# PSUM bank choice for the last selected table, split of the early feature slots, and order of the last block's PE work in the DLRM tower kernel

A Trainium2 kernel in raw Bass, reviewed for correctness before it was run.

## The reference

~~~python
import numpy as np
import jax
import jax.numpy as jnp
def _softmax(x, axis=-1):
    return jax.nn.softmax(x, axis=axis)
def _gelu(x):
    return jax.nn.gelu(x, approximate=True)
def _silu(x):
    return jax.nn.silu(x)
def _sigmoid(x):
    return jax.nn.sigmoid(x)
def _layernorm(x, axis=-1, eps=1e-05):
    m = jnp.mean(x, axis=axis, keepdims=True)
    v = jnp.var(x, axis=axis, keepdims=True)
    return (x - m) / jnp.sqrt(v + eps)
def _scatter_add(tgt, idx, src, axis=0):
    return tgt.at[idx].add(src)
def _segment_sum(src, seg, n):
    return jax.ops.segment_sum(src, seg, n)
kernel_name = 'mk_dlrm_tower_d1_rec_r8_3512b1'
def setup_inputs(seed: int=0):
    np.random.seed(seed)
    _w = jnp.asarray
    def _rec_inputs():
        import jax
        import jax.numpy as jnp
        _tk = jax.random.key(seed)
        ids = jnp.stack([jax.random.randint(jax.random.fold_in(_tk, 200 + f), (512,), 0, v, jnp.int32) for f, v in enumerate([125000, 1250, 1000, 12500, 12500, 1250, 1000, 1000, 1000, 1250, 1000, 1000, 1250, 1250, 1000, 1250, 12500, 12500, 1000, 1000, 12500, 1250, 1250, 1000, 1250, 1000])], axis=1)
        tbl_0 = 0.05 * jax.random.normal(jax.random.fold_in(_tk, 500 + 0), (125000, 128), jnp.float32)
        tbl_1 = 0.05 * jax.random.normal(jax.random.fold_in(_tk, 500 + 1), (1250, 128), jnp.float32)
        tbl_2 = 0.05 * jax.random.normal(jax.random.fold_in(_tk, 500 + 2), (1000, 128), jnp.float32)
        tbl_3 = 0.05 * jax.random.normal(jax.random.fold_in(_tk, 500 + 3), (12500, 128), jnp.float32)
        tbl_4 = 0.05 * jax.random.normal(jax.random.fold_in(_tk, 500 + 4), (12500, 128), jnp.float32)
        tbl_5 = 0.05 * jax.random.normal(jax.random.fold_in(_tk, 500 + 5), (1250, 128), jnp.float32)
        tbl_6 = 0.05 * jax.random.normal(jax.random.fold_in(_tk, 500 + 6), (1000, 128), jnp.float32)
        tbl_7 = 0.05 * jax.random.normal(jax.random.fold_in(_tk, 500 + 7), (1000, 128), jnp.float32)
        tbl_8 = 0.05 * jax.random.normal(jax.random.fold_in(_tk, 500 + 8), (1000, 128), jnp.float32)
        tbl_9 = 0.05 * jax.random.normal(jax.random.fold_in(_tk, 500 + 9), (1250, 128), jnp.float32)
        tbl_10 = 0.05 * jax.random.normal(jax.random.fold_in(_tk, 500 + 10), (1000, 128), jnp.float32)
        tbl_11 = 0.05 * jax.random.normal(jax.random.fold_in(_tk, 500 + 11), (1000, 128), jnp.float32)
        tbl_12 = 0.05 * jax.random.normal(jax.random.fold_in(_tk, 500 + 12), (1250, 128), jnp.float32)
        tbl_13 = 0.05 * jax.random.normal(jax.random.fold_in(_tk, 500 + 13), (1250, 128), jnp.float32)
        tbl_14 = 0.05 * jax.random.normal(jax.random.fold_in(_tk, 500 + 14), (1000, 128), jnp.float32)
        tbl_15 = 0.05 * jax.random.normal(jax.random.fold_in(_tk, 500 + 15), (1250, 128), jnp.float32)
        tbl_16 = 0.05 * jax.random.normal(jax.random.fold_in(_tk, 500 + 16), (12500, 128), jnp.float32)
        tbl_17 = 0.05 * jax.random.normal(jax.random.fold_in(_tk, 500 + 17), (12500, 128), jnp.float32)
        tbl_18 = 0.05 * jax.random.normal(jax.random.fold_in(_tk, 500 + 18), (1000, 128), jnp.float32)
        tbl_19 = 0.05 * jax.random.normal(jax.random.fold_in(_tk, 500 + 19), (1000, 128), jnp.float32)
        tbl_20 = 0.05 * jax.random.normal(jax.random.fold_in(_tk, 500 + 20), (12500, 128), jnp.float32)
        tbl_21 = 0.05 * jax.random.normal(jax.random.fold_in(_tk, 500 + 21), (1250, 128), jnp.float32)
        tbl_22 = 0.05 * jax.random.normal(jax.random.fold_in(_tk, 500 + 22), (1250, 128), jnp.float32)
        tbl_23 = 0.05 * jax.random.normal(jax.random.fold_in(_tk, 500 + 23), (1000, 128), jnp.float32)
        tbl_24 = 0.05 * jax.random.normal(jax.random.fold_in(_tk, 500 + 24), (1250, 128), jnp.float32)
        tbl_25 = 0.05 * jax.random.normal(jax.random.fold_in(_tk, 500 + 25), (1000, 128), jnp.float32)
        _rk = jax.random.fold_in(_tk, 7)
        r_dense_features = -0.000292821 + 1.00034 * jax.random.normal(jax.random.fold_in(_rk, 101), (512, 128), jnp.float32)
        W_top1 = 0.0405887 * jax.random.normal(jax.random.fold_in(_tk, 801), (607, 512), jnp.float32)
        W_top2 = 0.0441942 * jax.random.normal(jax.random.fold_in(_tk, 802), (512, 256), jnp.float32)
        W_top3 = 0.0625 * jax.random.normal(jax.random.fold_in(_tk, 803), (256, 1), jnp.float32)
        b_top1 = jnp.zeros((512,), jnp.float32)
        b_top2 = jnp.zeros((256,), jnp.float32)
        return (r_dense_features, ids, tbl_0, tbl_1, tbl_2, tbl_3, tbl_4, tbl_5, tbl_6, tbl_7, tbl_8, tbl_9, tbl_10, tbl_11, tbl_12, tbl_13, tbl_14, tbl_15, tbl_16, tbl_17, tbl_18, tbl_19, tbl_20, tbl_21, tbl_22, tbl_23, tbl_24, tbl_25, W_top1, b_top1, W_top2, b_top2, W_top3)
    r_dense_features, ids, tbl_0, tbl_1, tbl_2, tbl_3, tbl_4, tbl_5, tbl_6, tbl_7, tbl_8, tbl_9, tbl_10, tbl_11, tbl_12, tbl_13, tbl_14, tbl_15, tbl_16, tbl_17, tbl_18, tbl_19, tbl_20, tbl_21, tbl_22, tbl_23, tbl_24, tbl_25, W_top1, b_top1, W_top2, b_top2, W_top3 = _rec_inputs()
    def _L0_rec_setup():
        import jax, jax.numpy as jnp
        import numpy as np
        F = 26
        _TRIU_I, _TRIU_J = np.triu_indices(F + 1, k=1)
        key = jax.random.key(seed)
        k1, k2 = jax.random.split(key)
        B, D = (4096, 128)
        dense_features = jax.random.normal(k1, (B, D), dtype=jnp.float32)
        sparse_features = jax.random.normal(k2, (B, F, D), dtype=jnp.float32)
        return {'dense_features': dense_features, 'sparse_features': sparse_features}
    _L0_rec_all = _L0_rec_setup()
    _L0_rec_in = {k: v for k, v in _L0_rec_all.items() if k in ()}
    del _L0_rec_all
    return {'r_dense_features': r_dense_features, 'ids': ids, 'tbl_0': tbl_0, 'tbl_1': tbl_1, 'tbl_2': tbl_2, 'tbl_3': tbl_3, 'tbl_4': tbl_4, 'tbl_5': tbl_5, 'tbl_6': tbl_6, 'tbl_7': tbl_7, 'tbl_8': tbl_8, 'tbl_9': tbl_9, 'tbl_10': tbl_10, 'tbl_11': tbl_11, 'tbl_12': tbl_12, 'tbl_13': tbl_13, 'tbl_14': tbl_14, 'tbl_15': tbl_15, 'tbl_16': tbl_16, 'tbl_17': tbl_17, 'tbl_18': tbl_18, 'tbl_19': tbl_19, 'tbl_20': tbl_20, 'tbl_21': tbl_21, 'tbl_22': tbl_22, 'tbl_23': tbl_23, 'tbl_24': tbl_24, 'tbl_25': tbl_25, 'W_top1': W_top1, 'b_top1': b_top1, 'W_top2': W_top2, 'b_top2': b_top2, 'W_top3': W_top3}
def reference(r_dense_features, ids, tbl_0, tbl_1, tbl_2, tbl_3, tbl_4, tbl_5, tbl_6, tbl_7, tbl_8, tbl_9, tbl_10, tbl_11, tbl_12, tbl_13, tbl_14, tbl_15, tbl_16, tbl_17, tbl_18, tbl_19, tbl_20, tbl_21, tbl_22, tbl_23, tbl_24, tbl_25, W_top1, b_top1, W_top2, b_top2, W_top3):
    import jax
    import jax.numpy as jnp
    def _L0_rec_ref(dense_features, sparse_features):
        import jax, jax.numpy as jnp
        import numpy as np
        F = 26
        _TRIU_I, _TRIU_J = np.triu_indices(F + 1, k=1)
        combined = jnp.concatenate([dense_features[:, None, :], sparse_features], axis=1)
        interactions = jnp.einsum('bfd,bgd->bfg', combined, combined)
        interactions_flat = interactions[:, _TRIU_I, _TRIU_J]
        return jnp.concatenate([dense_features, interactions_flat], axis=1)
    e = jnp.stack([tbl_0[ids[:, 0]], tbl_1[ids[:, 1]], tbl_2[ids[:, 2]], tbl_3[ids[:, 3]], tbl_4[ids[:, 4]], tbl_5[ids[:, 5]], tbl_6[ids[:, 6]], tbl_7[ids[:, 7]], tbl_8[ids[:, 8]], tbl_9[ids[:, 9]], tbl_10[ids[:, 10]], tbl_11[ids[:, 11]], tbl_12[ids[:, 12]], tbl_13[ids[:, 13]], tbl_14[ids[:, 14]], tbl_15[ids[:, 15]], tbl_16[ids[:, 16]], tbl_17[ids[:, 17]], tbl_18[ids[:, 18]], tbl_19[ids[:, 19]], tbl_20[ids[:, 20]], tbl_21[ids[:, 21]], tbl_22[ids[:, 22]], tbl_23[ids[:, 23]], tbl_24[ids[:, 24]], tbl_25[ids[:, 25]]], axis=1)
    z = _L0_rec_ref(r_dense_features, e)
    z = z.reshape(z.shape[0], -1)
    h = jnp.concatenate([z, r_dense_features], axis=1)
    h = jnp.maximum(h @ W_top1 + b_top1, 0.0)
    h = jnp.maximum(h @ W_top2 + b_top2, 0.0)
    y = h @ W_top3
    return y
_drawn_inputs = setup_inputs
def setup_inputs(seed=0):
    import zlib
    import numpy as np
    out = dict(_drawn_inputs(seed))
    spreads = {'b_top1': (0.0, 0.1), 'b_top2': (0.0, 0.1)}
    factors = {}
    for name, (base, spread) in spreads.items():
        noise = np.random.default_rng([zlib.crc32(name.encode()), seed]).standard_normal(out[name].shape)
        drawn = base * np.exp(spread * noise) if base else spread * noise
        out[name] = jnp.asarray(drawn.astype(out[name].dtype))
    for name, factor in factors.items():
        out[name] = (out[name] * factor).astype(out[name].dtype)
    return out
~~~

## The kernel before

This version passed the check below.

~~~python
from contextlib import ExitStack
import concourse.bass as bass
from concourse import mybir
F32 = mybir.dt.float32
F32R = mybir.dt.float32r
I32 = mybir.dt.int32
ALU = mybir.AluOpType
ACT = mybir.ActivationFunctionType
P = 128
D = 128
BATCH = 512
BLOCKS = BATCH // P
TABLES = 26
SLOTS = TABLES + 1
PAD = 32
Q = 4
LOW = 3
CHUNKS = (SLOTS - LOW) // Q
assert CHUNKS * Q == SLOTS - LOW and SLOTS + LOW - 1 <= PAD
GCOLS = SLOTS
HID1, HID2 = 512, 256
NC1 = HID1 // P
SELECTED = (2, 6, 7, 8, 10, 11)
GATHERED = tuple(t for t in range(TABLES) if t not in SELECTED)
SEL = len(SELECTED)
EARLY = SEL + 1
SEL_ROWS = 1024
KSEL = SEL_ROWS // P
K_DVE = [KSEL - 1 - i % 2 for i in range(SEL)]
NG = len(GATHERED)
QUARTERS = 4
QS = P // QUARTERS
PER_TILE = QS // Q
TILES = QUARTERS
PER_DMA = P // QS
REST = NG % PER_DMA
def gather_plan():
    whole = NG - REST
    plan = []
    for quarter in range(QUARTERS):
        s = quarter * QS
        gathers = []
        if quarter == 0 and REST % 2:
            gathers.append((NG - 1, 1, s, P))
        if quarter % 2 == 0 and REST >= 2:
            gathers.append((whole, 2, s, 2 * QS))
        gathers += [(t, PER_DMA, s, QS) for t in range(0, whole, PER_DMA)]
        first = (len(gathers) + 1) // 2
        plan += [gathers[:first], gathers[first:]]
    return plan
def merged(gathers):
    out = []
    for m, (t, n, s, ns) in enumerate(gathers):
        if out and out[-1][3:] == (n, s, ns) and out[-1][2] + n * out[-1][1] == t:
            out[-1] = (out[-1][0], out[-1][1] + 1, *out[-1][2:])
        else:
            out.append((m, 1, t, n, s, ns))
    return out
PLAN = gather_plan()
NGRP = len(PLAN)
assert NGRP == 2 * QUARTERS and max(map(len, PLAN)) <= 4
HALF_GRPS = QUARTERS
GATHERS = sum(len(group) for group in PLAN)
FIRST_GATHER = [sum(len(group) for group in PLAN[:i]) for i in range(NGRP)]
def build(nc, numbers_d, sel_ids_d, ident_d, dense_t_d, sel_tbl_d, tables_d,
          w1_pairs_d, w1_dense_d, b1_d, w2_d, b2_d, w3_d, y_d):
    ctx = ExitStack()
    with ctx:
        def sb(name, shape, dt=F32):
            return ctx.enter_context(nc.sbuf_tensor(name, shape, dt))
        def ps(name, shape):
            return ctx.enter_context(nc.psum_tensor(name, shape, F32))
        def sem(name):
            return ctx.enter_context(nc.semaphore(name))
        numbers = sb("numbers", [P, 2 * BLOCKS * GATHERS + KSEL], I32)
        ids = numbers[:, 0:BLOCKS * GATHERS]
        base = numbers[:, BLOCKS * GATHERS:2 * BLOCKS * GATHERS]
        row_number = numbers[:, 2 * BLOCKS * GATHERS:]
        idx = sb("idx", [P, BLOCKS * GATHERS], I32)
        sel_ids = sb("sel_ids", [P, SEL, BATCH], I32)
        row_id = sb("row_id", [P, KSEL])
        ident = sb("ident", [P, P])
        sel_tbl = [sb(f"sel_tbl{i}", [P, KSEL, D]) for i in range(SEL)]
        tbl_hi = [sb(f"tbl_hi{i}", [P, KSEL, D], F32R) for i in range(2)]
        tbl_lo = [sb(f"tbl_lo{i}", [P, KSEL, D], F32R) for i in range(2)]
        onehot = [sb(f"onehot{i}", [P, KSEL, BATCH], F32R) for i in range(2)]
        early = sb("early", [P, EARLY, BATCH])
        rows = sb("rows", [P, GATHERS, D])
        feat_t = sb("feat_t", [P, P, PAD])
        pairs = sb("pairs", [P, CHUNKS, P])
        w1_pairs = sb("w1_pairs", [P, CHUNKS, HID1])
        w1_dense2 = sb("w1_dense2", [P, 2, HID1])
        w1_dense = sb("w1_dense", [P, HID1])
        b1 = sb("b1", [P, NC1])
        w2 = sb("w2", [P, NC1, HID2])
        b2 = sb("b2", [P, HID2])
        w3 = sb("w3", [P, HID2])
        hid1_t = sb("hid1_t", [P, NC1, P])
        hid2 = sb("hid2", [P, HID2])
        hid2_w3 = sb("hid2_w3", [P, HID2])
        distance = sb("distance", [P, BATCH])
        y = sb("y", [P, BLOCKS])
        ps_tr = [ps(f"ps_tr{i}", [P, 4, P]) for i in range(2)]
        ps_gram = [ps(f"ps_gram{i}", [P, 2, 512]) for i in range(2)]
        ps_l1 = [ps(f"ps_l1{i}", [P, 2, 256]) for i in range(2)]
        ps_sel = [ps_gram[i // 2][:, i % 2, :] for i in range(4)]
        ps_l2 = ps_gram[1][:, 0, 0:HID2]
        numbers_in = sem("numbers_in")
        idx_ready = sem("idx_ready")
        row_id_set = sem("row_id_set")
        sel_ids_in = [sem(f"sel_ids_in{i}") for i in range(SEL)]
        sel_tbl_in = [sem(f"sel_tbl_in{i}") for i in range(SEL)]
        ident_in = sem("ident_in")
        dense_in = sem("dense_in")
        w1_dense_in = sem("w1_dense_in")
        w1_in = sem("w1_in")
        w2_in = sem("w2_in")
        b1_in = sem("b1_in")
        w3_in = sem("w3_in")
        rows_in = [sem(f"rows_in{i}") for i in range(NGRP)]
        low_slots = sem("low_slots")
        pairs_zero = sem("pairs_zero")
        below_dve = sem("below_dve")
        below_act = sem("below_act")
        hid2_biased = sem("hid2_biased")
        distance_done = sem("distance_done")
        w1_dense_sum = sem("w1_dense_sum")
        hi_done = sem("hi_done")
        lo_done = sem("lo_done")
        onehot_dve = sem("onehot_dve")
        onehot_act = sem("onehot_act")
        sel_done = sem("sel_done")
        early_psum = sem("early_psum")
        early_feat = sem("early_feat")
        tr_done = sem("tr_done")
        feat_dve = sem("feat_dve")
        feat_act = sem("feat_act")
        gram_done = sem("gram_done")
        pairs_dve = sem("pairs_dve")
        pairs_act = sem("pairs_act")
        l1_done = sem("l1_done")
        hid1_act = sem("hid1_act")
        hid1_dve = sem("hid1_dve")
        l2_done = sem("l2_done")
        y_done = sem("y_done")
        out_done = sem("out_done")
        block = ctx.enter_context(nc.Block())
        def pairs_out(engine, copy, tile, quads, below, below_count):
            src = ps_gram[tile % 2][:, :, 0:PER_TILE // 2 * Q * GCOLS].rearrange(
                "p h (n j g) -> p h n j g", n=PER_TILE // 2, j=Q)
            own = src[:, :, :, :, LOW:SLOTS].rearrange("p h n j (k q) -> p h n j k q", q=Q)
            dst = pairs[:, :, tile * QS:(tile + 1) * QS].rearrange("p k (h n j) -> p h n j k", h=2, j=Q)
            for j in quads:
                last = copy(dst[96:128, :, :, j, CHUNKS - 2:CHUNKS], src[32 * j:32 * j + 32, :, :, j, 0:2])
            last.then_inc(below, 1)
            for q in range(Q):
                if q == Q - 1:
                    engine.wait_ge(below, below_count)
                for j in quads:
                    last = copy(dst[32 * q:32 * q + SLOTS, :, :, j, :],
                                own[32 * j:32 * j + SLOTS, :, :, j, :, q])
            return last
        @block.sync
        def _(sp):
            sp.dma_start(numbers[:], numbers_d).then_inc(numbers_in, 16)
            for i in range(SEL):
                sp.dma_start(sel_tbl[i][:], sel_tbl_d[i]).then_inc(sel_tbl_in[i], 16)
                sp.dma_start(sel_ids[:, i, :], sel_ids_d[i, :].partition_broadcast(P)).then_inc(sel_ids_in[i], 16)
            sp.dma_start(early[:, 0, :], dense_t_d).then_inc(dense_in, 16)
            sp.dma_start(ident[:], ident_d).then_inc(ident_in, 16)
            sp.dma_start(w1_dense2[:], w1_dense_d).then_inc(w1_dense_in, 16)
            sp.dma_start(w1_pairs[:], w1_pairs_d).then_inc(w1_in, 16)
            sp.dma_start(b1[:], b1_d).then_inc(b1_in, 16)
            sp.dma_start(w2[:], w2_d).then_inc(w2_in, 16)
            sp.dma_start(b2[:], b2_d.partition_broadcast(P)).then_inc(w3_in, 16)
            sp.dma_start(w3[:], w3_d.partition_broadcast(P)).then_inc(w3_in, 16)
            sp.wait_ge(y_done, BLOCKS)
            sp.dma_start(y_d, y[:]).then_inc(out_done, 16)
            sp.wait_ge(out_done, 16)
        def feat_out(copy, i):
            for m, count, t0, n, s0, ns in merged(PLAN[i]):
                g = EARLY + t0
                last = copy(feat_t[:, s0:s0 + ns, g:g + n * count].rearrange("d s f -> d f s"),
                            ps_tr[i % 2][:, m:m + count, :].rearrange("d m (f s) -> d (m f) s", f=n))
            return last
        @block.gpsimd
        def _(pool):
            pool.wait_ge(numbers_in, 16)
            nc.gpsimd.tensor_tensor(idx[:], ids, base, ALU.add).then_inc(idx_ready, 1)
            pool.wait_ge(idx_ready, 1)
            for c in range(BLOCKS):
                for i, gathers in enumerate(PLAN):
                    if c >= 1:
                        pool.wait_ge(tr_done, (c - 1) * NGRP + i + 1)
                    for n in range(FIRST_GATHER[i], FIRST_GATHER[i] + len(gathers)):
                        col = c * GATHERS + n
                        pool.indirect_dma_start(
                            out=rows[:, n, :], out_offset=None, in_=tables_d,
                            in_offset=bass.IndirectOffsetOnAxis(ap=idx[:, col:col + 1], axis=0),
                        ).then_inc(rows_in[i], 16)
        @block.tensor
        def _(pe):
            def transposes(c, i):
                quarter = i // 2
                pe.wait_ge(rows_in[i], (c + 1) * (16 * len(PLAN[i])))
                if i % 2 == 0:
                    pe.wait_ge(feat_dve, c * HALF_GRPS + (1 + quarter))
                elif quarter >= 1:
                    pe.wait_ge(feat_act, c * HALF_GRPS + quarter)
                for m in range(len(PLAN[i])):
                    last = nc.tensor.transpose(ps_tr[i % 2][:, m, :], rows[:, FIRST_GATHER[i] + m, :], ident[:])
                last.then_inc(tr_done, 1)
            def quarter_transposes(c, quarter):
                transposes(c, 2 * quarter)
                transposes(c, 2 * quarter + 1)
            def gram(c, tile):
                pe.wait_ge(feat_dve, c * HALF_GRPS + (tile + 2))
                pe.wait_ge(feat_act, c * HALF_GRPS + (tile + 1))
                if tile == 0:
                    pe.wait_ge(early_feat, c + 1)
                    pe.wait_ge(low_slots, c + 1)
                if tile >= 2:
                    pe.wait_ge(pairs_dve, c * TILES + (tile - 1))
                    pe.wait_ge(pairs_act, c * TILES + (tile - 1))
                for n in range(PER_TILE):
                    s = tile * QS + n * Q
                    half, m = divmod(n, PER_TILE // 2)
                    last = nc.tensor.matmul(
                        ps_gram[tile % 2][:, half, m * Q * GCOLS:(m + 1) * Q * GCOLS],
                        feat_t[:, s:s + Q, :].rearrange("d s f -> d (s f)"),
                        feat_t[:, s:s + Q, 0:GCOLS], start=True, stop=True)
                last.then_inc(gram_done, 1)
            def hidden1_dense(c):
                for h in range(NC1):
                    nc.tensor.matmul(ps_l1[h // 2][:, h % 2, 0:P], w1_dense[:, h * P:(h + 1) * P],
                                     early[:, 0, bass.ts(c, P)], start=(h % 2 == 0), stop=False,
                                     skip_group_check=True)
            def hidden1_pairs(c):
                pe.wait_ge(pairs_dve, (c + 1) * TILES)
                pe.wait_ge(pairs_act, (c + 1) * TILES)
                for h in range(NC1):
                    for k in range(CHUNKS):
                        last = nc.tensor.matmul(ps_l1[h // 2][:, h % 2, 0:P], w1_pairs[:, k, h * P:(h + 1) * P],
                                                pairs[:, k, :], start=False, stop=(k == CHUNKS - 1),
                                                skip_group_check=True)
                    if h % 2 == 1:
                        last.then_inc(l1_done, 1)
            def hidden2(c):
                for h in range(NC1):
                    if h == 0:
                        pe.wait_ge(hid1_act, c + 1)
                    if h == 2:
                        pe.wait_ge(hid1_dve, c + 1)
                    last = nc.tensor.matmul(ps_l2, hid1_t[:, h, :], w2[:, h, :], start=(h == 0), stop=(h == NC1 - 1))
                last.then_inc(l2_done, 1)
            for i in range(SEL):
                if i == SEL - 2:
                    pe.wait_ge(ident_in, 16)
                    quarter_transposes(0, 0)
                pe.wait_ge(hi_done, i + 1)
                if i >= 4:
                    pe.wait_ge(sel_done, i - 3)
                for k in range(KSEL):
                    if k < K_DVE[i]:
                        pe.wait_ge(onehot_dve, sum(K_DVE[:i]) + k + 1)
                    else:
                        pe.wait_ge(onehot_act, i * KSEL + k - sum(K_DVE[:i + 1]) + 1)
                    nc.tensor.matmul(ps_sel[i % 4], tbl_hi[i % 2][:, k, :], onehot[i % 2][:, k, :],
                                     start=(k == 0), stop=False)
                pe.wait_ge(lo_done, i + 1)
                for k in range(KSEL):
                    last = nc.tensor.matmul(ps_sel[i % 4], tbl_lo[i % 2][:, k, :], onehot[i % 2][:, k, :],
                                            start=False, stop=(k == KSEL - 1))
                last.then_inc(early_psum, 1)
            quarter_transposes(0, 1)
            gram(0, 0)
            pe.wait_ge(dense_in, 16)
            pe.wait_ge(w1_dense_sum, 1)
            pe.wait_ge(w1_in, 16)
            pe.wait_ge(w2_in, 16)
            with pe.Fori(0, BLOCKS - 1) as c:
                quarter_transposes(c, 2)
                gram(c, 1)
                quarter_transposes(c, 3)
                gram(c, 2)
                gram(c, 3)
                hidden1_dense(c)
                quarter_transposes(c + 1, 0)
                hidden1_pairs(c)
                quarter_transposes(c + 1, 1)
                hidden2(c)
                gram(c + 1, 0)
            c = BLOCKS - 1
            quarter_transposes(c, 2)
            gram(c, 1)
            gram(c, 2)
            transposes(c, 6)
            hidden1_dense(c)
            transposes(c, 7)
            gram(c, 3)
            hidden1_pairs(c)
            hidden2(c)
        @block.scalar
        def _(act):
            def repeated_slots(c):
                nc.scalar.copy(feat_t[:, :, SLOTS:SLOTS + LOW - 1].rearrange("d s f -> d f s"),
                               early[:, 1:LOW, bass.ts(c, P)]).then_inc(low_slots, 1)
            def early_slots(c):
                nc.scalar.copy(feat_t[:, :, 0:EARLY].rearrange("d s f -> d f s"),
                               early[:, :, bass.ts(c, P)]).then_inc(early_feat, 1)
            def gathered_slots(c, quarter):
                for i in (2 * quarter, 2 * quarter + 1):
                    if i % 2 == 1:
                        act.wait_ge(tr_done, c * NGRP + (i + 1))
                        feat_out(nc.scalar.copy, i).then_inc(feat_act, 1)
            def interactions(c, tile):
                act.wait_ge(gram_done, c * TILES + (tile + 1))
                pairs_out(act, nc.scalar.copy, tile, (0, 1), below_act, c * TILES + (tile + 1)).then_inc(pairs_act, 1)
            def second_half(c):
                gathered_slots(c, 2)
                interactions(c, 1)
                gathered_slots(c, 3)
                interactions(c, 2)
                interactions(c, 3)
            def hidden1(c):
                act.wait_ge(l1_done, c * 2 + 1)
                for h in range(2):
                    last = nc.scalar.activation(hid1_t[:, h, :], ps_l1[0][:, h, 0:P], ACT.Relu, bias=b1[:, h:h + 1])
                last.then_inc(hid1_act, 1)
            for i in range(SEL):
                act.wait_ge(sel_tbl_in[i], 16)
                if i >= 2:
                    act.wait_ge(early_psum, i - 1)
                nc.scalar.copy(tbl_hi[i % 2][:], sel_tbl[i][:]).then_inc(hi_done, 1)
                act.wait_ge(row_id_set, 1)
                act.wait_ge(sel_ids_in[i], 16)
                for k in range(K_DVE[i], KSEL):
                    n = i * KSEL + k - sum(K_DVE[:i + 1])
                    if n >= 1:
                        act.wait_ge(onehot_act, n)
                    nc.scalar.activation(distance[:], sel_ids[:, i, :], ACT.Abs, bias=row_id[:, k:k + 1],
                                         scale=-1.0).then_inc(distance_done, 1)
                    act.wait_ge(distance_done, n + 1)
                    nc.scalar.activation(onehot[i % 2][:, k, :], distance[:], ACT.Relu, bias=1.0,
                                         scale=-1.0).then_inc(onehot_act, 1)
                if i >= 1:
                    act.wait_ge(early_psum, i)
                    nc.scalar.copy(early[:, i, :], ps_sel[(i - 1) % 4]).then_inc(sel_done, 1)
            act.wait_ge(feat_dve, 1)
            act.wait_ge(sel_done, LOW - 1)
            repeated_slots(0)
            gathered_slots(0, 0)
            act.wait_ge(early_psum, SEL)
            nc.scalar.copy(early[:, SEL, :], ps_sel[(SEL - 1) % 4]).then_inc(sel_done, 1)
            act.wait_ge(sel_done, SEL)
            act.wait_ge(dense_in, 16)
            act.wait_ge(b1_in, 16)
            act.wait_ge(pairs_zero, 1)
            early_slots(0)
            gathered_slots(0, 1)
            interactions(0, 0)
            with act.Fori(0, BLOCKS - 1) as c:
                second_half(c)
                repeated_slots(c + 1)
                early_slots(c + 1)
                gathered_slots(c + 1, 0)
                hidden1(c)
                gathered_slots(c + 1, 1)
                interactions(c + 1, 0)
            second_half(BLOCKS - 1)
            hidden1(BLOCKS - 1)
        @block.vector
        def _(dve):
            nc.vector.memset(feat_t[:, :, SLOTS + LOW - 1:PAD], 0.0).then_inc(feat_dve, 1)
            nc.vector.memset(pairs[:], 0.0).then_inc(pairs_zero, 1)
            dve.wait_ge(numbers_in, 16)
            nc.vector.tensor_copy(row_id[:], row_number).then_inc(row_id_set, 1)
            dve.wait_ge(row_id_set, 1)
            for i in range(SEL):
                dve.wait_ge(sel_ids_in[i], 16)
                if i >= 2:
                    dve.wait_ge(early_psum, i - 1)
                for k in range(K_DVE[i]):
                    nc.vector.tensor_scalar(onehot[i % 2][:, k, :], sel_ids[:, i, :], row_id[:, k:k + 1],
                                            None, ALU.is_equal).then_inc(onehot_dve, 1)
                dve.wait_ge(hi_done, i + 1)
                nc.vector.tensor_tensor(tbl_lo[i % 2][:], sel_tbl[i][:], tbl_hi[i % 2][:].bitcast(F32),
                                        ALU.subtract).then_inc(lo_done, 1)
            def gathered_slots(c, quarter):
                for i in (2 * quarter, 2 * quarter + 1):
                    if i % 2 == 0:
                        dve.wait_ge(tr_done, c * NGRP + (i + 1))
                        feat_out(nc.vector.tensor_copy, i).then_inc(feat_dve, 1)
            def interactions(c, tile):
                dve.wait_ge(gram_done, c * TILES + (tile + 1))
                pairs_out(dve, nc.vector.tensor_copy, tile, (2, 3), below_dve, c * TILES + (tile + 1)).then_inc(pairs_dve, 1)
            def second_half(c):
                gathered_slots(c, 2)
                interactions(c, 1)
                gathered_slots(c, 3)
                interactions(c, 2)
                interactions(c, 3)
            def hidden1(c):
                dve.wait_ge(l1_done, c * 2 + 2)
                for h in range(2, 4):
                    last = nc.vector.tensor_scalar(hid1_t[:, h, :], ps_l1[1][:, h % 2, 0:P], b1[:, h:h + 1], 0.0,
                                                   ALU.add, ALU.max)
                last.then_inc(hid1_dve, 1)
            def output(c):
                dve.wait_ge(l2_done, c + 1)
                nc.vector.tensor_tensor(hid2[:], ps_l2, b2[:], ALU.add).then_inc(hid2_biased, 1)
                dve.wait_ge(hid2_biased, c + 1)
                nc.vector.scalar_tensor_tensor(out=hid2_w3[:], in0=hid2[:], scalar=0.0, in1=w3[:], op0=ALU.max,
                                               op1=ALU.mult, accum_out=y[:, bass.ts(c, 1)]).then_inc(y_done, 1)
            gathered_slots(0, 0)
            gathered_slots(0, 1)
            dve.wait_ge(w1_dense_in, 16)
            nc.vector.tensor_tensor(w1_dense[:], w1_dense2[:, 0, :], w1_dense2[:, 1, :],
                                    ALU.add).then_inc(w1_dense_sum, 1)
            dve.wait_ge(b1_in, 16)
            dve.wait_ge(w3_in, 32)
            dve.wait_ge(pairs_zero, 1)
            interactions(0, 0)
            with dve.Fori(0, BLOCKS - 1) as c:
                second_half(c)
                gathered_slots(c + 1, 0)
                hidden1(c)
                output(c)
                gathered_slots(c + 1, 1)
                interactions(c + 1, 0)
            second_half(BLOCKS - 1)
            hidden1(BLOCKS - 1)
            output(BLOCKS - 1)
def kernel(**inputs):
    import numpy as np
    import concourse.bacc as bacc
    from concourse.bass_utils import run_bass_kernel_spmd
    nc = bacc.Bacc("TRN2", target_bir_lowering=False, num_devices=1)
    arrays = {}
    def give(name, a):
        name = "in_" + name
        arrays[name] = np.ascontiguousarray(a)
        return nc.dram_tensor(name, arrays[name].shape, mybir.dt.from_np(arrays[name].dtype),
                              kind="ExternalInput").ap()
    ids = np.asarray(inputs["ids"])
    dense = np.asarray(inputs["r_dense_features"])
    w1 = np.asarray(inputs["W_top1"])
    slot_feature = [0] + [1 + t for t in SELECTED] + [1 + t for t in GATHERED]
    tri_i, tri_j = np.triu_indices(SLOTS, k=1)
    pair_row = {(int(i), int(j)): D + n for n, (i, j) in enumerate(zip(tri_i, tri_j))}
    w1_pairs = np.zeros((P, CHUNKS, HID1), w1.dtype)
    places = {(f, g): (PAD * ((g - LOW) % Q) + f, (g - LOW) // Q) for g in range(LOW, SLOTS) for f in range(g)}
    for f in range(LOW - 1):
        for g in range(f + 1, LOW):
            places[f, g] = (PAD * (Q - 1) + SLOTS + g - 1, CHUNKS - 2 + f)
    for (f, g), (row, chunk) in places.items():
        i, j = sorted((slot_feature[f], slot_feature[g]))
        w1_pairs[row, chunk] = w1[pair_row[i, j]]
    sel_tbl = np.zeros((SEL, SEL_ROWS, D), np.float32)
    for n, t in enumerate(SELECTED):
        sel_tbl[n, :inputs[f"tbl_{t}"].shape[0]] = np.asarray(inputs[f"tbl_{t}"])
    tbl_rows = [inputs[f"tbl_{t}"].shape[0] for t in GATHERED]
    first_row = np.concatenate([[0], np.cumsum(tbl_rows)[:-1]]).astype(np.int32)
    ids_cols, base_cols = [], []
    for c in range(BLOCKS):
        for gathers in PLAN:
            for t0, n, s0, ns in gathers:
                samples = slice(c * P + s0, c * P + s0 + ns)
                ids_cols.append(np.concatenate([ids[samples, GATHERED[t]] for t in range(t0, t0 + n)]))
                base_cols.append(np.repeat(first_row[t0:t0 + n], ns))
    row_number = np.arange(SEL_ROWS, dtype=np.int32).reshape(P, KSEL)
    args = [
        give("numbers", np.concatenate([np.stack(ids_cols, axis=1), np.stack(base_cols, axis=1), row_number], axis=1)),
        give("sel_ids", ids[:, list(SELECTED)].T),
        give("ident", np.eye(P, dtype=np.float32)),
        give("dense_t", dense.T),
        give("sel_tbl", sel_tbl.reshape(SEL, P, KSEL, D)),
        give("tables", np.concatenate([np.asarray(inputs[f"tbl_{t}"]) for t in GATHERED])),
        give("w1_pairs", w1_pairs),
        give("w1_dense", np.stack([w1[:D], w1[-D:]], axis=1)),
        give("b1", np.asarray(inputs["b_top1"]).reshape(NC1, P).T),
        give("w2", np.asarray(inputs["W_top2"]).reshape(NC1, P, HID2).transpose(1, 0, 2)),
        give("b2", np.asarray(inputs["b_top2"])),
        give("w3", np.asarray(inputs["W_top3"]).reshape(HID2)),
    ]
    y = nc.dram_tensor("out_y", (P, BLOCKS), F32, kind="ExternalOutput").ap()
    build(nc, *args, y)
    result = run_bass_kernel_spmd(nc, [arrays], core_ids=[0])
    return np.asarray(result.results[0]["out_y"]).T.reshape(BATCH, 1)
~~~

## The change

The change shortens the path from the last one-hot table lookup to the first Gram matmul. The sixth selected table gets its PSUM bank in `ps_gram[1]` through `sel_bank`, so `gram(0, 0)`, which writes `ps_gram[0]`, need not wait until all of that lookup has been copied out. The first six early slots go into `feat_t` while the last lookup still runs, and the seventh follows straight from PSUM by `last_selected_slot`, with its own semaphore `last_early_feat`. In the last block both groups of quarter 3 are transposed together before `hidden1_dense`.

~~~diff
--- before.py
+++ after.py
@@ -102,9 +102,10 @@
         y = sb("y", [P, BLOCKS])
         ps_tr = [ps(f"ps_tr{i}", [P, 4, P]) for i in range(2)]
         ps_gram = [ps(f"ps_gram{i}", [P, 2, 512]) for i in range(2)]
         ps_l1 = [ps(f"ps_l1{i}", [P, 2, 256]) for i in range(2)]
-        ps_sel = [ps_gram[i // 2][:, i % 2, :] for i in range(4)]
+        sel_bank = [i % 4 for i in range(SEL - 1)] + [3]
+        ps_sel = [ps_gram[bank // 2][:, bank % 2, :] for bank in sel_bank]
         ps_l2 = ps_gram[1][:, 0, 0:HID2]
         numbers_in = sem("numbers_in")
         idx_ready = sem("idx_ready")
         row_id_set = sem("row_id_set")
@@ -131,8 +132,9 @@
         onehot_act = sem("onehot_act")
         sel_done = sem("sel_done")
         early_psum = sem("early_psum")
         early_feat = sem("early_feat")
+        last_early_feat = sem("last_early_feat")
         tr_done = sem("tr_done")
         feat_dve = sem("feat_dve")
         feat_act = sem("feat_act")
         gram_done = sem("gram_done")
@@ -218,8 +220,9 @@
                 pe.wait_ge(feat_act, c * HALF_GRPS + (tile + 1))
                 if tile == 0:
                     pe.wait_ge(early_feat, c + 1)
                     pe.wait_ge(low_slots, c + 1)
+                    pe.wait_ge(last_early_feat, c + 1)
                 if tile >= 2:
                     pe.wait_ge(pairs_dve, c * TILES + (tile - 1))
                     pe.wait_ge(pairs_act, c * TILES + (tile - 1))
                 for n in range(PER_TILE):
@@ -257,24 +260,25 @@
                 if i == SEL - 2:
                     pe.wait_ge(ident_in, 16)
                     quarter_transposes(0, 0)
                 pe.wait_ge(hi_done, i + 1)
-                if i >= 4:
-                    pe.wait_ge(sel_done, i - 3)
+                if sel_bank[i] in sel_bank[:i]:
+                    pe.wait_ge(sel_done, i - sel_bank[:i][::-1].index(sel_bank[i]))
                 for k in range(KSEL):
                     if k < K_DVE[i]:
                         pe.wait_ge(onehot_dve, sum(K_DVE[:i]) + k + 1)
                     else:
                         pe.wait_ge(onehot_act, i * KSEL + k - sum(K_DVE[:i + 1]) + 1)
-                    nc.tensor.matmul(ps_sel[i % 4], tbl_hi[i % 2][:, k, :], onehot[i % 2][:, k, :],
+                    nc.tensor.matmul(ps_sel[i], tbl_hi[i % 2][:, k, :], onehot[i % 2][:, k, :],
                                      start=(k == 0), stop=False)
                 pe.wait_ge(lo_done, i + 1)
                 for k in range(KSEL):
-                    last = nc.tensor.matmul(ps_sel[i % 4], tbl_lo[i % 2][:, k, :], onehot[i % 2][:, k, :],
+                    last = nc.tensor.matmul(ps_sel[i], tbl_lo[i % 2][:, k, :], onehot[i % 2][:, k, :],
                                             start=False, stop=(k == KSEL - 1))
                 last.then_inc(early_psum, 1)
             quarter_transposes(0, 1)
             gram(0, 0)
+            pe.wait_ge(sel_done, SEL)
             pe.wait_ge(dense_in, 16)
             pe.wait_ge(w1_dense_sum, 1)
             pe.wait_ge(w1_in, 16)
             pe.wait_ge(w2_in, 16)
@@ -293,11 +297,10 @@
             c = BLOCKS - 1
             quarter_transposes(c, 2)
             gram(c, 1)
             gram(c, 2)
-            transposes(c, 6)
+            quarter_transposes(c, 3)
             hidden1_dense(c)
-            transposes(c, 7)
             gram(c, 3)
             hidden1_pairs(c)
             hidden2(c)
         @block.scalar
@@ -305,10 +308,12 @@
             def repeated_slots(c):
                 nc.scalar.copy(feat_t[:, :, SLOTS:SLOTS + LOW - 1].rearrange("d s f -> d f s"),
                                early[:, 1:LOW, bass.ts(c, P)]).then_inc(low_slots, 1)
             def early_slots(c):
-                nc.scalar.copy(feat_t[:, :, 0:EARLY].rearrange("d s f -> d f s"),
-                               early[:, :, bass.ts(c, P)]).then_inc(early_feat, 1)
+                nc.scalar.copy(feat_t[:, :, 0:SEL].rearrange("d s f -> d f s"),
+                               early[:, 0:SEL, bass.ts(c, P)]).then_inc(early_feat, 1)
+            def last_selected_slot(source):
+                nc.scalar.copy(feat_t[:, :, SEL], source).then_inc(last_early_feat, 1)
             def gathered_slots(c, quarter):
                 for i in (2 * quarter, 2 * quarter + 1):
                     if i % 2 == 1:
                         act.wait_ge(tr_done, c * NGRP + (i + 1))
@@ -344,26 +349,29 @@
                     nc.scalar.activation(onehot[i % 2][:, k, :], distance[:], ACT.Relu, bias=1.0,
                                          scale=-1.0).then_inc(onehot_act, 1)
                 if i >= 1:
                     act.wait_ge(early_psum, i)
-                    nc.scalar.copy(early[:, i, :], ps_sel[(i - 1) % 4]).then_inc(sel_done, 1)
+                    nc.scalar.copy(early[:, i, :], ps_sel[i - 1]).then_inc(sel_done, 1)
             act.wait_ge(feat_dve, 1)
             act.wait_ge(sel_done, LOW - 1)
             repeated_slots(0)
             gathered_slots(0, 0)
+            act.wait_ge(sel_done, SEL - 1)
+            act.wait_ge(dense_in, 16)
+            early_slots(0)
             act.wait_ge(early_psum, SEL)
-            nc.scalar.copy(early[:, SEL, :], ps_sel[(SEL - 1) % 4]).then_inc(sel_done, 1)
+            last_selected_slot(ps_sel[SEL - 1][:, 0:P])
+            nc.scalar.copy(early[:, SEL, :], ps_sel[SEL - 1]).then_inc(sel_done, 1)
             act.wait_ge(sel_done, SEL)
-            act.wait_ge(dense_in, 16)
             act.wait_ge(b1_in, 16)
             act.wait_ge(pairs_zero, 1)
-            early_slots(0)
             gathered_slots(0, 1)
             interactions(0, 0)
             with act.Fori(0, BLOCKS - 1) as c:
                 second_half(c)
                 repeated_slots(c + 1)
                 early_slots(c + 1)
+                last_selected_slot(early[:, SEL, bass.ts(c + 1, P)])
                 gathered_slots(c + 1, 0)
                 hidden1(c)
                 gathered_slots(c + 1, 1)
                 interactions(c + 1, 0)
~~~

## The check

The check is the build for the chip, then a run in the instruction-level simulator with its race detector on. The run must end, and the outputs must be finite and agree with the reference within bounds. The ways it can end:

A. it passes
B. a data race: two accesses to the same memory (SBUF, PSUM or DRAM) that nothing orders, a PSUM bank conflict among them
C. a semaphore race: a wait that different increments can meet, or an increment or clear that is not ordered with a wait and can change what the wait sees
D. deadlock or hang: instructions wait on each other for ever, whether the build finds the cycle, the simulator stops, or the run times out
E. NaN or inf turns up in an output or on the way
F. wrong values: finite, but they differ from the reference by more than the check allows
G. a read of memory that was never written or still holds another tile's data, or an access out of bounds
H. the build refuses the kernel: no space, an operand or instruction that the hardware rules do not allow, or a check of the builder such as low-precision accumulation
I. the chip stops the program with an error

## The review, before the run

**PSUM banks of the lookups.** `sel_bank` is [0, 1, 2, 3, 0, 3].
- The rewritten wait gives, for i = 4, a reversed prefix [3, 2, 1, 0] and index 3, so `sel_done >= 1`: lookup 0 has left bank 0.
- For i = 5 the reversed prefix is [0, 3, 2, 1, 0] and the index of 3 is 1, so `sel_done >= 4`: lookup 3 has left bank 3.
- ACT makes the fourth increment in its trip i = 4, which needs only `early_psum >= 4`, and PE has given that before its own i = 4. There is no cycle.

**gram(0, 0) against the lookups.** It writes banks 0 and 1.
- The last reader of bank 0 is the copy of lookup 4, the fifth `sel_done`. ACT waits `sel_done, SEL - 1` before `early_slots(0)`, and PE waits `early_feat`, so the order is transitive.
- Bank 1 was last used by lookup 1, covered by the same wait.
- While ACT reads bank 3 twice, PE writes only banks 0 and 1 of the four in `sel_bank`, so there is no bank conflict.

**gram(0, 1) against bank 3.** It is the first writer of `ps_gram[1]` after the lookups. The added `pe.wait_ge(sel_done, SEL)` before the loop holds it until the full copy to `early[:, SEL, :]` has completed. The direct read in `last_selected_slot` is ordered by `last_early_feat`. This is the place that deserves the least trust, since `early_feat` no longer implies that bank 3 is free, but the wait closes it.

**feat_t coverage.** `early_slots` writes slots 0 to 5 and `last_selected_slot` writes slot 6. `EARLY` is 7, so gathered slots still start at 7. `ps_sel[SEL - 1][:, 0:P]` holds the samples of block 0, the same [128, 128] shape as `feat_t[:, :, SEL]`. Later blocks take `early[:, SEL, bass.ts(c + 1, P)]`.

**Reads of early.** `early_slots(0)` needs `early` rows 0 to 5: row 0 by `dense_in`, rows 1 to 5 by `sel_done >= 5`. Row 6 is first read in the loop, after `act.wait_ge(sel_done, SEL)`. The later write of row 6 is disjoint from PE's read of row 0.

**last_early_feat counts.** One increment comes before the loop and one in each of three trips, four in all. `gram(c, 0)` waits `c + 1` for c = 0 to 3, and only ACT increments it.

**Reuse of slot 6 over trips.** ACT rewrites it after `second_half(c)`, whose `interactions(c, 3)` waits `gram_done >= 4c + 4`, so every Gram matmul of block c has read it. The next reader waits on `last_early_feat`.

**Deadlock at the start.** ACT reaches `early_psum >= 6` after `gathered_slots(0, 0)`, which needs `tr_done >= 2`; PE gives that at i = 4. PE's `quarter_transposes(0, 1)` needs `feat_dve >= 2` and `feat_act >= 1`, both from quarter 0. PE's wait for six `sel_done` is met before ACT waits on `gram_done`.

**Tail order.** Group 6 waits `feat_dve >= 4c + 4` and group 7 waits `feat_act >= 4c + 3`; both come from quarter 2, which ACT and DVE drain before `interactions(c, 1)`. `tr_done` keeps the order 6, 7. `hidden1_dense(3)` writes `ps_l1` after `hidden2(2)` has waited for both readers.

**ps_l2 in bank 2.** `gram(c + 1, 1)` waits `feat_dve` from quarter 1, which DVE issues after `output(c)`. This is unchanged.

**Build and numerics.** There is one more semaphore and no new memory. Slicing an AP and a dynamic `bass.ts` source already occur in the passing version. Slot 6 holds the same fp32 values as before, without the SBUF round trip for block 0. The lookup matmul fills all 512 columns before ACT reads them.

Chances: A 93%, B 3%, C 1%, D 1%, E 0.3%, F 0.8%, G 0.4%, H 0.4%, I 0.1%.
Forecast: A.

## The result

The version passed the check.

## An earlier try

An earlier version of this change failed with a data race:

~~~text
PsumBankConflict: PSUM bank conflict (core 0): PE WRITE(ps_gram0) and the earlier Activation READ(ps_gram0) both use PSUM bank 3, partitions 0-31, and nothing orders them: the earlier instruction is Activation instruction #34 and engine PE is only synchronized with Activation instructions through #33. Two engines may not access one 2048-byte PSUM bank within the same 32-partition quadrant at the same time, reads included and whether or not their bytes overlap (here partitions 0-127 on Activation and 0-127 on PE): the bank is one single-ported RAM per partition and the hardware does not arbitrate. On trn2 the NEFF runs to completion and NRT reports TRAINIUM_NC_ERROR_TYPE_PSUM_COLLISION (NRT_EXEC_COMPLETED_WITH_ERR, code 1004), a colliding read can return corrupted data and a colliding Activation or DVE write is mostly dropped; measured for every pairing of a PE write, an Activation read or write and a DVE read or write in one block, clean across quadrants and across banks. Order the two with a semaphore wait, or put them on different banks. (neuron-cc's scheduler fences such pairs, in a pass concourse does not run; Tile serializes the accesses to each PSUM bank.)
[cut]
~~~

From that version to this one:

~~~diff
--- before.py
+++ after.py
@@ -103,7 +103,8 @@
         ps_tr = [ps(f"ps_tr{i}", [P, 4, P]) for i in range(2)]
         ps_gram = [ps(f"ps_gram{i}", [P, 2, 512]) for i in range(2)]
         ps_l1 = [ps(f"ps_l1{i}", [P, 2, 256]) for i in range(2)]
-        ps_sel = [ps_gram[i // 2][:, i % 2, :] for i in range(4)]
+        sel_bank = [i % 4 for i in range(SEL - 1)] + [3]
+        ps_sel = [ps_gram[bank // 2][:, bank % 2, :] for bank in sel_bank]
         ps_l2 = ps_gram[1][:, 0, 0:HID2]
         numbers_in = sem("numbers_in")
         idx_ready = sem("idx_ready")
@@ -260,22 +261,23 @@
                     pe.wait_ge(ident_in, 16)
                     quarter_transposes(0, 0)
                 pe.wait_ge(hi_done, i + 1)
-                if i >= 4:
-                    pe.wait_ge(sel_done, i - 3)
+                if sel_bank[i] in sel_bank[:i]:
+                    pe.wait_ge(sel_done, i - sel_bank[:i][::-1].index(sel_bank[i]))
                 for k in range(KSEL):
                     if k < K_DVE[i]:
                         pe.wait_ge(onehot_dve, sum(K_DVE[:i]) + k + 1)
                     else:
                         pe.wait_ge(onehot_act, i * KSEL + k - sum(K_DVE[:i + 1]) + 1)
-                    nc.tensor.matmul(ps_sel[i % 4], tbl_hi[i % 2][:, k, :], onehot[i % 2][:, k, :],
+                    nc.tensor.matmul(ps_sel[i], tbl_hi[i % 2][:, k, :], onehot[i % 2][:, k, :],
                                      start=(k == 0), stop=False)
                 pe.wait_ge(lo_done, i + 1)
                 for k in range(KSEL):
-                    last = nc.tensor.matmul(ps_sel[i % 4], tbl_lo[i % 2][:, k, :], onehot[i % 2][:, k, :],
+                    last = nc.tensor.matmul(ps_sel[i], tbl_lo[i % 2][:, k, :], onehot[i % 2][:, k, :],
                                             start=False, stop=(k == KSEL - 1))
                 last.then_inc(early_psum, 1)
             quarter_transposes(0, 1)
             gram(0, 0)
+            pe.wait_ge(sel_done, SEL)
             pe.wait_ge(dense_in, 16)
             pe.wait_ge(w1_dense_sum, 1)
             pe.wait_ge(w1_in, 16)
@@ -348,7 +350,7 @@
                                          scale=-1.0).then_inc(onehot_act, 1)
                 if i >= 1:
                     act.wait_ge(early_psum, i)
-                    nc.scalar.copy(early[:, i, :], ps_sel[(i - 1) % 4]).then_inc(sel_done, 1)
+                    nc.scalar.copy(early[:, i, :], ps_sel[i - 1]).then_inc(sel_done, 1)
             act.wait_ge(feat_dve, 1)
             act.wait_ge(sel_done, LOW - 1)
             repeated_slots(0)
@@ -357,8 +359,8 @@
             act.wait_ge(dense_in, 16)
             early_slots(0)
             act.wait_ge(early_psum, SEL)
-            last_selected_slot(ps_sel[(SEL - 1) % 4][:, 0:P])
-            nc.scalar.copy(early[:, SEL, :], ps_sel[(SEL - 1) % 4]).then_inc(sel_done, 1)
+            last_selected_slot(ps_sel[SEL - 1][:, 0:P])
+            nc.scalar.copy(early[:, SEL, :], ps_sel[SEL - 1]).then_inc(sel_done, 1)
             act.wait_ge(sel_done, SEL)
             act.wait_ge(b1_in, 16)
             act.wait_ge(pairs_zero, 1)
~~~

## Which parts matter

Each of these was run through the same check:

- the change without its part at lines 222 to 262 (from `if tile >= 2:`) of the kernel before: failed with a data race ("RaceCondition: Single-core race (core 0) / WRITE(feat_t) without proper synchronization with prior op READ(feat_t) which is PE instruction #107, but this WRITE is only synchronized with PE instructions through #101. / Prior Instruction I-527 :  PE Matmult wait:S[low_slots]>=1 out=[dt.float32@ps_gram0_set:[[1024, 128], [1, 108]]] in=[dt.float32@feat_t_set:[[4096, 128], [32, 4], [1, 27]], dt.float32@feat_t_set:[[4096, 128], [1, 128]]] start_tensor_calc=True stop_tensor_calc=True tile_size=(128, 128) tile_position=(0, 0) ")
- the change without its part at lines 353 to 366 (from `act.wait_ge(early_psum, SEL)`) of the kernel before: deadlocked ("DeadlockException: Deadlock detected! / simulate(): machine quiescent with 57 timeline(s) still parked — deadlock: /   core 0 I-1122: parked on SemWait { wait: SyncWait { sync_type: semaphore, id: 148, ant_name: Some("gram_done"), wait_mode: sem_ge_imm, wait_value: Some(1), wait_reg: None }, receive_overhead_ns: 7 }")

## Why

**The last lookup's bank against `gram(0, 0)`.** The pass rests on `sel_bank = [i % 4 for i in range(SEL - 1)] + [3]`.
- ACT reads the last lookup twice: `last_selected_slot(ps_sel[SEL - 1][:, 0:P])`, then the full copy into `early[:, SEL, :]`. `gram(0, 0)` waits only for the first, through `last_early_feat`.
- In the earlier try the lookup lay in `ps_gram[0][:, 1, :]`, which `gram(0, 0)` writes from its fifth matmul on. The tool calls it PSUM bank 3, which is not entry 3 of `sel_bank`. It reported PE synchronized with ACT through #33 while #34 read that bank.
- Counting compute instructions only, ACT has 29 in the lookup loop, then `repeated_slots(0)` 30, one copy in `gathered_slots(0, 0)` 31, `early_slots(0)` 32, `last_selected_slot` 33 and the full copy 34.
- Now both reads are in `ps_gram[1][:, 1, :]`, and `gram(0, 0)` writes only `ps_gram[0]`. The last ACT read of that tile before `gram(0, 0)` is the copy of lookup 4. `act.wait_ge(sel_done, SEL - 1)` precedes `early_slots(0)`, and PE waits for `early_feat`.

**Slot 6 of `feat_t`.** `pe.wait_ge(last_early_feat, c + 1)` orders its write before the Gram reads.
- The first left-out run removed this line, together with the rewritten bank wait. It reported a write of `feat_t` racing PE #107, the write being ordered with PE only through #101.
- On PE, six lookups of 16 matmuls and five transposes make 101. Five more transposes make 106, so #107 is the first matmul of `gram(0, 0)`.
- The write is therefore ordered after the last lookup but not after the next transposes. That fits `last_selected_slot`, which follows `act.wait_ge(early_psum, SEL)`. The printed line does not name the writer.

**Counts of `last_early_feat`.** ACT increments it once before the loop and once in each of three trips. `gram` waits for 1 to 4.
- In the second left-out run both calls of `last_selected_slot` were gone, while PE kept its wait.
- On PE that wait comes in `gram(0, 0)`, ahead of the matmuls and of `then_inc(gram_done, 1)`. On ACT the missing call comes ahead of `interactions(0, 0)`, which waits for `gram_done`.
- So PE waits for an increment that nobody makes, and the engines in `interactions(0, 0)` wait for PE. The report prints one parked wait, `gram_done` at 1, without an engine name.

**`gram(0, 1)` against the full copy.** It writes `ps_gram[1]`. `pe.wait_ge(sel_done, SEL)` orders it. So does `feat_act >= 2`, which `gram(0, 1)` waits for and ACT reaches in `gathered_slots(0, 1)`, after the full copy. A version without the added wait: not run.

**Bank reuse by lookup 5.** The new wait gives `sel_done >= 4`. `hi_done >= 6` already follows the copy of lookup 3 in ACT's order. The first left-out run had the old wait, `sel_done >= 2`, and what is printed of it reports no conflict there. The new wait alone left out: not run.

**Slot 6 in later blocks.** ACT rewrites it after `interactions(c, 3)`, which waits until `gram(c, 3)` has ended. The source row of `early` is complete after `act.wait_ge(sel_done, SEL)`.

**The tail.** `transposes(3, 7)` waits for `feat_act >= 15`, which ACT reaches in `gathered_slots(3, 2)`, before it needs group 7. The old order beside the rest of the change: not run.

**Not settled.** Each left-out run removed several lines at once, so no single line is isolated. The speed gained is not shown.

## On a chip

By the Trainium skill's page "PSUM — Partial Sum Buffer", the chip does not arbitrate two engines on one bank and quadrant, so a run rests on the semaphore order that the code gives and in which the check found no gap. Nothing shown tells how the chip rounds the `float32r` halves of the selected tables, which the change leaves as they were, or whether the new order is faster.

## The review in hindsight

The forecast was right. The deciding step is "While ACT reads bank 3 twice, PE writes only banks 0 and 1": it places both ACT reads of the last lookup away from the tile that `gram(0, 0)` writes. That is the spot where the earlier try failed. The count "four in all" for `last_early_feat` is the other half, and the second left-out run shows what a missing increment does.

There is a small omission. The review names `gram(0, 1)` against the last lookup's bank as the place of least trust and says of `pe.wait_ge(sel_done, SEL)` that "the wait closes it". It did not look at the waits that `gram(0, 1)` already has. With `tile` 1 and `c` 0 it waits for `feat_act >= 2`, and ACT makes that increment in `gathered_slots(0, 1)`, after the full copy. The place was therefore closed twice.

In the same way `sel_done >= 4` for lookup 5 was credited alone, although `hi_done >= 6` follows the same copy on ACT. More trust was owed to that place, and the least to `gram(0, 0)`, whose waits can be met before the full copy has finished.

## What to carry to other kernels

When one completion signal is split so that a consumer may start sooner, list every access the producer still makes after the first signal, and compare its memory, and in PSUM its banks, with what the consumer reads or writes. In the earlier try the consumer waited for the first of two reads and wrote the bank of the second with nothing to order the two. Then count the new semaphore from both ends: in the left-out runs, each of which removed other lines too, the check found a race with the wait gone, and the kernel hung with the increments gone.
